# A change to a kernel

A Trainium2 kernel in Tile. Each change is traced through the code before it is run; then its result is given, and at the end why.

## The inputs

From the reference program:

~~~python
kernel_name = 'mk_prb_d2_jaxref_r8_13e44b'
~~~

The reference program's inputs, by name, type and shape:

~~~text
L0_attn_x: float32 [16, 256, 256]
L0_attn_w_qkv: float32 [256, 768]
L0_attn_w_out: float32 [256, 256]
L0_ffn_wq_gate: int32 [704, 256]
L0_ffn_s_gate: float32 [704]
L0_ffn_wq_up: int32 [704, 256]
L0_ffn_s_up: float32 [704]
L0_ffn_wq_down: int32 [256, 704]
L0_ffn_s_down: float32 [256]
L1_attn_Wq: float32 [16, 16, 16]
L1_attn_Wdkv: float32 [16, 64, 16]
L1_attn_Wuk: float32 [16, 64, 16]
L1_attn_Wuv: float32 [16, 64, 16]
L1_attn_ln_g: float32 [16, 64]
L1_attn_ln_b: float32 [16, 64]
L1_attn_Wo_h: float32 [16, 16, 16]
L1_attn_Wo: float32 [256, 256]
L1_attn_bo: float32 [256]
L1_ffn_gate_w: float32 [256, 32]
L1_ffn_wg: float32 [32, 256, 96]
L1_ffn_wu: float32 [32, 256, 96]
L1_ffn_wd: float32 [32, 96, 256]
L1_ffn_sg: float32 [256, 192]
L1_ffn_su: float32 [256, 192]
L1_ffn_sd: float32 [192, 256]
~~~

## The kernel

This version passes the check below. Parts that the changes do not touch are left out, as marked.

~~~python
from contextlib import ExitStack
import concourse.bass as bass
import concourse.tile as tile
from concourse import mybir
from concourse.bass import ds
from concourse.masks import make_identity
from concourse._compat import with_exitstack
F32 = mybir.dt.float32
F32R = mybir.dt.float32r
BF = mybir.dt.bfloat16
HP = mybir.dt.float16
I32 = mybir.dt.int32
# ... lines 13 to 15 left out
AX = mybir.AxisListType
PSUM = bass.MemoryType.PSUM
DRAM = bass.MemoryType.DRAM
P = 128
E = 256
H = 16
HID = 704
NEXP = 32
FE = 96
FS = 192
TOPK = 6
# ... lines 27 to 33 left out
ET = mybir.EngineType
# ... lines 35 to 37 left out
FIRST = 4
R0 = 3
TAIL = (0, 2, 0, 1, 0, 2, 0, 1, 2)
class Ctx:
    pass
def pause(n):
    for _ in range(n):
        yield
# ... lines 46 to 52 left out
def split_bf3(nc, pool, dst, src, tag, eng=None):
# ... lines 54 to 108 left out
        nc.gpsimd.iota(tmp, pattern=[[1, 16], [16, 8]], base=0, channel_multiplier=0)
    else:
        nc.gpsimd.iota(tmp, pattern=[[1, 128]], base=0, channel_multiplier=0)
    nc.vector.tensor_copy(natf, tmp)
    ps = psp.tile([P, 512], F32, tag="pj", name="mk_ps", bufs=7)
# ... lines 114 to 134 left out
def load_hl(nc, wp, tp, src, shape, name, parts=P):
# ... lines 136 to 151 left out
            ps = psp.tile([P, 512], F32, tag="pj", name="wq_ps", bufs=7)
# ... lines 153 to 162 left out
            ps = psp.tile([P, 512], F32, tag="pj", name="wq_ps", bufs=7)
# ... lines 164 to 191 left out
def usual(nc, tp, psp, w, flag):
# ... lines 193 to 201 left out
    ones = tp.tile([P, P], F32, name="us_ones")
# ... lines 203 to 211 left out
    ps = psp.tile([P, 512], F32, tag="pj", name="us_ps", bufs=7)
# ... lines 213 to 217 left out
    ps = psp.tile([P, 512], F32, tag="pj", name="us_ps2", bufs=7)
# ... lines 219 to 223 left out
def setup_l1(nc, wp, tp, psp, c, w):
    bm = tp.tile([P, 8], F32, name="bm")
    nc.vector.memset(bm, 1.0)
    nc.gpsimd.affine_select(out=bm, in_=bm, pattern=[[-16, 8]], compare_op=ALU.is_ge, fill=0.0, base=0, channel_multiplier=1)
    nc.gpsimd.affine_select(out=bm, in_=bm, pattern=[[16, 8]], compare_op=ALU.is_ge, fill=0.0, base=15, channel_multiplier=-1)
# ... lines 229 to 237 left out
    def rows(name):
# ... lines 239 to 267 left out
    ps = psp.tile([P, 512], F32, tag="pj", name="l1ps", bufs=7)
# ... lines 269 to 283 left out
        ps = psp.tile([P, 512], F32, tag="pj", name="l1ps", bufs=7)
# ... lines 285 to 288 left out
            ps = psp.tile([P, 512], F32, tag="pj", name="l1ps", bufs=7)
# ... lines 290 to 292 left out
            ps = psp.tile([P, 512], F32, tag="pj", name="l1ps", bufs=7)
# ... lines 294 to 296 left out
            ps = psp.tile([P, 512], F32, tag="pj", name="l1ps", bufs=7)
# ... lines 298 to 316 left out
        ps = psp.tile([P, 512], F32, tag="pj", name="l1ps", bufs=7)
# ... lines 318 to 320 left out
        ps = psp.tile([P, 512], F32, tag="pj", name="l1ps", bufs=7)
# ... lines 322 to 341 left out
class Attn:
# ... lines 343 to 345 left out
        self.sb, self.ps, self.pt, self.dr = pools
# ... lines 347 to 360 left out
            ps = self.ps.tile([P, 512], F32, tag="pj", name="S", bufs=7)
# ... lines 362 to 378 left out
        ps = self.ps.tile([P, 512], F32, tag="pj", name="mps", bufs=7)
# ... lines 380 to 392 left out
    def values(self, b, u):
# ... lines 394 to 400 left out
            ps = self.ps.tile([P, 512], F32, tag="pj", name="T", bufs=7)
# ... lines 402 to 436 left out
        if self.layer == 0:
            dst = ot.rearrange("p (j g f i) -> p g f j i", j=16, g=4, f=2)[:, hh]
# ... lines 439 to 441 left out
    def normalized(self, b):
        nc = self.nc
        ot = self.ot.pop(b)
        d = self.dr.tile([E, E], F32, tag="od", name="od")
        dn = self.dr.tile([H, E], F32, tag="dn", name="dn")
# ... lines 447 to 452 left out
        yield from pause(WAIT[0])
        den = self.sb.tile([P, 32], F32, tag="den", name="den")
        nc.sync.dma_start(den, dn.rearrange("j (a x) -> (j a) x", a=8))
        yield from pause(WAIT[1])
        nc.vector.reciprocal(den, den)
        yield from pause(WAIT[2])
        di = self.dr.tile([H, E], F32, tag="di", name="di")
# ... lines 460 to 462 left out
        yield from pause(WAIT[3])
        rd = self.sb.tile([P, 2, E], F32, tag="rdl", name="rdl")
        dv = di.rearrange("(c j) x -> c j x", c=2)
        for cc in range(2):
            nc.sync.dma_start(rd[:, cc], dv[cc].unsqueeze(1).to_broadcast([8, 16, E]))
        yield from pause(WAIT[4])
        nc.gpsimd.tensor_tensor(out=od, in0=od, in1=rd, op=ALU.mult)
# ... lines 470 to 473 left out
        yield from split_steps(nc, hi, lo, od, nc.gpsimd)
        self.od[b] = hi, lo
    def tokens(self, b, t):
        nc = self.nc
        ot = self.ot[b]
        ps = self.ps.tile([P, 512], F32, tag="pj", name="otp", bufs=7)
# ... lines 480 to 487 left out
        on = self.od[b][:, t].rearrange("p (h d) -> p h d", d=16)
        nc.vector.tensor_tensor(
            out=on.rearrange("p (c g) d -> p g c d", c=4), in0=pv[:, :, :, 0:16],
            in1=rec.unsqueeze(3).to_broadcast([P, 4, 4, 16]), op=ALU.mult,
        )
def weave(main, fill, lead=0):
    out, done = list(fill[:lead]), 0
    fill = fill[lead:]
    for n, u in enumerate(main):
        upto = len(fill) * n // len(main)
        out += fill[done:upto] + [u]
        done = upto
    return out + fill[done:]
class Line:
    def __init__(self, needs):
        self.open, self.begun, self.needs = {}, set(), needs
    def step(self):
        for key in [k for k, g in self.open.items() if next(g, self) is self]:
            del self.open[key]
    def run(self, units):
        for f, *a in units:
            name = f"{f.__name__}{f.__self__.layer}" if hasattr(f, "__self__") else f.__name__
            need = self.needs[name](*a) if name in self.needs else ()
            self.step()
            assert all(k in self.begun for k in need if k[1] >= 0), (name, a)
            while any(k in self.open for k in need):
                self.step()
            self.begun.add((name, *a))
            g = f(*a)
            if g is not None and next(g, self) is not self:
                self.open[(name, *a)] = g
    def finish(self, keep=()):
        while any(k[0] not in keep for k in self.open):
            self.step()
NEEDS = dict(
# ... lines 523 to 525 left out
    ffn_gu=lambda b, ch: [("prep_t", b)],
    raw_load=lambda b, n: [("qk", b, n)],
    v_load=lambda b: [("vproj", b), ("values0", b - 2, 7)],
    ffn_dn=lambda b: [("ffn_gu", b, 5), ("ffn_gu", b, 4)],
    maxrows0=lambda b: [("scores0", b, 7)],
    values0=lambda b, u: [("maxrows0", b)],
    normalized0=lambda b: [("values0", b, 7), ("normalized0", b - 1)],
    outproj=lambda b: [("normalized0", b), ("ffn_dn", b)],
    l1_ln=lambda b: [("outproj", b), ("ffn_dn", b), ("l1_xs", b - 1)],
# ... lines 535 to 540 stand in the diff
    sh_gu=lambda b, ch: [("l1_t", b), ("sh_dn", b - 1)],
    sh_dn=lambda b: [("sh_gu", b, 0), ("sh_gu", b, 1)],
    load=lambda b: [("l1_k", b), ("values1", b - 3, 7)],
    load_v=lambda b: [("l1_gv", b, 1), ("values1", b - 3, 7)],
    maxrows1=lambda b: [("scores1", b, 7)],
    values1=lambda b, u: [("maxrows1", b)],
    tokens1=lambda b, t: [("values1", b, 7)],
    norm_t=lambda b: [("tokens1", b, 0), ("tokens1", b, 1)],
    proj=lambda b: [("norm_t", b), ("sh_dn", b)],
)
def load_stacks(nc, q, k, qd, kd):
    for i in range(6):
        for t, d, term in ((q, qd, QT), (k, kd, KT)):
            nc.sync.dma_start(t[16 * i : 16 * i + 16], d[term[i]].rearrange("(j d) t -> d j t", d=16))
def body(tc, nc, c, w, g, general):
# ... lines 556 to 562 stand in the diff
    def pool(stack_, name, bufs=1, **kw):
        return stack_.enter_context(tc.tile_pool(name=name, bufs=bufs, reuse_waits="tile", **kw))
    ps = pool(ctx, "ps", space=PSUM)
    def pj(name):
        return ps.tile([P, 512], F32, tag="pj", name=name, bufs=7)
    wa = pool(ca, "wa")
# ... lines 569 to 572 left out
    for i in range(nst + 1):
        v = wa.tile([P, 2 * H, 32], F32, name=f"v{i}")
        nc.gpsimd.memset(v[:, :, 16:32], 1.0)
        vs.append(v)
# ... lines 577 to 579 left out
    at0 = Attn(nc, c, 0, lambda b: sets[b % nst][0], lambda b: sets[b % nst][1], lambda b: vs[b % nst], (sa, ps, pt, dr), 0.25, general)
    at1 = Attn(nc, c, 1, lambda b: sets1[b % len(sets1)][0], lambda b: sets1[b % len(sets1)][1], lambda b: vs1[b % len(sets1)], (sa, ps, pt, dr), 0.125)
    st = [dict() for _ in range(NB)]
# ... lines 583 to 585 left out
    def x_load(b):
        st[b]["xi"] = sb.tile([P, 2, E], F32, tag="xi", name="xi")
        nc.sync.dma_start(st[b]["xi"], xf[:, 2 * b : 2 * b + 2, :])
    def prep_ln(b):
        s = st[b]
        s["xn"] = sb.tile([P, 2, E], F32, tag="xn", name="xn")
        yield from layernorm(nc, sb, s["xn"], s["xi"], c, "a")
    def prep_t(b):
# ... lines 594 to 596 left out
        p_ = pj("tps")
        for k in range(2):
            for t in range(2):
                nc.tensor.transpose(p_[:, k * E + t * P : k * E + t * P + P], s["xn"][:, t, k * P : k * P + P], c.ident)
        yield
        yield from split_steps(nc, s["hi"], s["lo"], p_.rearrange("p (k x) -> p k x", k=2))
    def qk(b, n):
        s = st[b]
        d = dr.tile([3, E, E], BF, tag=f"qk{n}", name=f"qk{n}")
        s3 = sb.tile([P, 3, 2, E], BF, tag="s3", name="s3", bufs=2)
        pq = pj("pq")
# ... lines 608 to 613 left out
        yield from split_bf3(nc, sb, s3.rearrange("p t f x -> p t (f x)"), pq, "bf3")
        nc.sync.dma_start(d.rearrange("t (f p) x -> p t f x", p=P), s3)
        s[f"qk{n}"] = d
    def raw_load(b, n):
# ... lines 618 to 623 left out
    def vproj(b):
        s = st[b]
        v = sb.tile([P, 2, E], F32, tag="t2", name="vt", bufs=2)
        pv = pj("pv")
# ... lines 628 to 635 left out
        s["vd"] = dr.tile([E, E], F32, tag="vd", name="vd")
# ... lines 637 to 648 left out
    def gated(n, p_, ah, al, func_scale, up_scale):
        g = sb.tile([P, E], F32, tag="g", name="g", bufs=3)
        nc.scalar.activation(g[:n], p_[:n, 0:E], AF.Silu, scale=func_scale)
        yield
        if up_scale is None:
            nc.vector.tensor_tensor(out=g[:n], in0=p_[:n, E:512], in1=g[:n], op=ALU.mult)
# ... lines 655 to 658 left out
    def ffn_gu(b, ch):
# ... lines 660 to 676 left out
        py = pj("py")
# ... lines 678 to 689 left out
    def outproj(b):
        s = st[b]
        hi, lo = at0.od.pop(b)
        py = pj("pyo")
# ... lines 694 to 699 left out
    def l1_ln(b):
# ... lines 701 to 705 left out
    def l1_t(b):
# ... lines 707 to 710 left out
        p_ = pj("tps")
# ... lines 712 to 718 left out
    def l1_gate(b):
# ... lines 720 to 726 left out
    def l1_route(b):
# ... lines 728 to 732 left out
        sc = sb.tile([P, 2, NEXP], F32, tag="sc", name="sc")
        nc.vector.tensor_scalar(sc, pg[:, 0 : 2 * NEXP].rearrange("p (t e) -> p t e", t=2), 1.0, None, ALU.add)
        nc.vector.reciprocal(sc, sc)
        yield
        ti = sb.tile([P, 2, 8], U32, tag="ti", name="ti")
        sm = sb.tile([P, 2], F32, tag="sm", name="sm")
        tw = meta[:, 2 * b : 2 * b + 2, 8:16]
        for t in range(2):
            nc.vector.max(out=tw[:, t], in_=sc[:, t])
            nc.vector.max_index(out=ti[:, t], in_max=tw[:, t], in_values=sc[:, t])
        nc.vector.tensor_copy(meta[:, 2 * b : 2 * b + 2, 0:TOPK], ti[:, :, 0:TOPK])
        yield
        nc.vector.tensor_reduce(sm, tw[:, :, 0:TOPK], AX.X, ALU.add)
        nc.vector.tensor_scalar(sm, sm, 1e-20, None, ALU.add)
        nc.vector.reciprocal(sm, sm)
        nc.vector.tensor_tensor(out=tw, in0=tw, in1=sm.unsqueeze(2).to_broadcast([P, 2, 8]), op=ALU.mult)
        yield
        nc.sync.dma_start(xnd[b][:, :, E:ROW], meta[:, 2 * b : 2 * b + 2])
    def l1_gv(b, t):
        s = st[b]
        xn = s["xn1"]
        p_ = pj("pgv")
        tk = slice(t * P, t * P + P)
        for k in range(2):
            mm3(nc, p_[:, k * E : k * E + E], s["h1"][:, k, tk], s["l1"][:, k, tk], c.gv[0][:, k], c.gv[1][:, k], True, True)
        yield
        rs = sb.tile([P, H], F32, tag="rs1", name="rs1", bufs=2)
        pk = p_.rearrange("p (k u x) -> p k u x", k=2, u=2)
# ... lines 761 to 763 left out
        nc.vector.tensor_tensor(out=z, in0=pk[:, :, 0], in1=xn[:, t].rearrange("p (k x) -> p k x", k=2), op=ALU.mult)
        nc.vector.tensor_reduce(rs, z.rearrange("p k (h d) -> p (k h) d", d=16), AX.X, ALU.add)
        nc.vector.tensor_scalar(rs, rs, 1.0 / 64, EPS, ALU.mult, ALU.add)
        yield
        nc.gpsimd.tensor_tensor(out=rs, in0=rs, in1=c.mhalf[:, 0:H], op=ALU.pow)
        yield from pause(WPOW)
        xh = xn[:, t].rearrange("p (h d) -> p h d", d=16)
        nc.gpsimd.tensor_tensor(out=xh, in0=xh,
                                in1=rs.unsqueeze(2).to_broadcast([P, H, 16]), op=ALU.mult)
        nc.vector.tensor_tensor(out=v1, in0=v1, in1=rs.unsqueeze(2).to_broadcast([P, H, 16]), op=ALU.mult)
        yield
        nc.gpsimd.tensor_tensor(out=v1, in0=v1, in1=c.vb.rearrange("p (h d) -> p h d", d=16), op=ALU.add)
# ... lines 776 to 779 left out
    def l1_xs(b):
        s = st[b]
        s["sh"] = sa.tile([P, 2, E], F32R, tag="onh", name="xsh")
        s["sl"] = sa.tile([P, 2, E], F32R, tag="onl", name="xsl")
        p_ = pj("tps")
        for k in range(2):
            for t in range(2):
                nc.tensor.transpose(p_[:, k * E + t * P : k * E + t * P + P], s["xn1"][:, t, k * P : k * P + P], c.ident)
        yield
        yield from split_steps(nc, s["sh"], s["sl"], p_.rearrange("p (k x) -> p k x", k=2))
    def l1_k(b):
        s = st[b]
        k3 = sb.tile([P, 3, 2, E], BF, tag="s3", name="k3", bufs=2)
        kf = sb.tile([P, 2, E], F32, tag="t2", name="kf", bufs=2)
        p_ = pj("pk1")
        for k in range(2):
            mm3(nc, p_[:, k * E : k * E + E], c.mk[0][:, k], c.mk[1][:, k], s["sh"][:, k], s["sl"][:, k], True, True)
        yield
        for k in range(2):
            nc.scalar.activation(kf[:, k], p_[:, k * E : k * E + E], AF.Identity, bias=c.ab[:, k : k + 1])
        yield from split_bf3(nc, sb, k3.rearrange("p t f x -> p t (f x)"), kf.rearrange("p k x -> p (k x)"), "bf3", nc.gpsimd)
        nc.sync.dma_start(kd1[b].rearrange("t (f p) x -> p t f x", p=P), k3)
    def sh_gu(b, ch):
# ... lines 803 to 806 left out
        p_ = pj("psh")
        cols = slice(ch * FE, ch * FE + FE)
        for i in range(2):
            for k in range(2):
                mm3(nc, p_[:FE, i * E : i * E + E], c.sgu[0][:, i, k, cols], c.sgu[1][:, i, k, cols], s["h1"][:, k], s["l1"][:, k], k == 0, k == 1)
        yield
        yield from gated(FE, p_, s["sah"][:, ch], s["sal"][:, ch], 1.0, None)
    def sh_dn(b):
        s = st[b]
        p_ = pj("psd")
        for t in range(2):
            for ch in range(2):
                tk = slice(t * P, t * P + P)
                mm3(nc, p_[:, t * E : t * E + E], s["sah"][:, ch, tk], s["sal"][:, ch, tk], c.sdn[0][:, ch], c.sdn[1][:, ch], ch == 0, ch == 1)
        yield
        nc.vector.tensor_tensor(out=s["x"], in0=s["x"], in1=p_.rearrange("p (t x) -> p t x", t=2), op=ALU.add)
        yield
        nc.gpsimd.tensor_tensor(out=s["x"], in0=s["x"], in1=c.bo.unsqueeze(1).to_broadcast([P, 2, E]), op=ALU.add)
        yield
# ... lines 826 to 939 stand in the diff
            bounds_check=bound, oob_is_err=False,
        )
        if group in groups:
            tc.declare_no_dep(ins.ins, group=group, reason="every slot is written once")
        groups.setdefault(group, []).append(ins.ins)
        tc.add_to_no_dep_group(group, ins.ins)
    def after_all(ins, group, first):
        if first is None:
            for g in groups[group]:
                tc.add_manual_dep(ins, g.name, mybir.DependencyInfo(mybir.DependencyClass.Sync, mybir.DependencyReason.DATA), reason="scattered rows")
        else:
            tc.add_manual_dep(ins, first.name, mybir.DependencyInfo(mybir.DependencyClass.NoSync, mybir.DependencyReason.DATA), reason="scattered rows")
        return first or ins
    def rows(b):
        xr = s2.tile([P, 2, ROW], F32, tag="xrow", name="xrow", bufs=3)
        nc.sync.dma_start(xr, xnd[b])
        for t in range(2):
            yield
# ... lines 958 to 965 stand in the diff
    def load_v(b):
        nc.sync.dma_start(vs1[b % len(sets1)], vd1[b])
    def norm_t(b):
        p_ = pj("tps")
        on = at1.od.pop(b)
        for t in range(2):
            for k in range(2):
                nc.tensor.transpose(p_[:, k * E + t * P : k * E + t * P + P], on[:, t, k * P : k * P + P], c.ident)
# ... lines 974 to 976 left out
        yield from split_steps(nc, hi, lo, p_.rearrange("p (k x) -> p k x", k=2))
        on_[b] = hi, lo
    def proj(b):
# ... lines 980 to 982 left out
        py = pj("pyo")
# ... lines 984 to 988 left out
        nc.vector.tensor_tensor(out=xt, in0=xt, in1=py.rearrange("p (t x) -> p t x", t=2), op=ALU.add)
        yield
        nc.sync.dma_start(x2d[b], xt)
    def weights(e):
        for e2 in range(e, min(e + 2, NEXP)):
            nc.sync.dma_start(gul[:, e2, :, 0:FE].bitcast(F32), w["wg"][e2].rearrange("(k p) f -> p k f", p=P))
            nc.sync.dma_start(gul[:, e2, :, FE : 2 * FE].bitcast(F32), w["wu"][e2].rearrange("(k p) f -> p k f", p=P))
        nc.sync.dma_start(dnl[:, e : e + 2].bitcast(F32), w["wd"][e : e + 2].rearrange("e f n -> f e n"))
    def units(*lists):
        return [u for u in lists if 0 <= u[1] < NB]
    line = Line(dict(
        NEEDS,
        load=lambda b: NEEDS["load"](b) + ([("values0", NB - 1 - (NB - 1 - b) % 2, 7)] if b < 2 else [("reorder", NB - 1, 3)]),
        load_v=lambda b: NEEDS["load_v"](b) + ([("values0", NB - 1 - (NB - 1 - b) % 2, 7)] if b < 2 else [("l1_gv", NB - 1, 1)]),
    ))
    with ExitStack() as cs:
        tp = pool(cs, "setup", side="right")
# ... lines 1006 to 1011 left out
    sb = pool(cl, "sb")
    def ticks(i):
        main = []
        for u in range(8):
            main += units((at1.scores, i, u), (at1.values, i - 1 - (u < 2), (u + 6) % 8), *([(load, i + 1)] if u == 3 else []), *([(load_v, i)] if u == 4 else []))
        fill = units((at1.tokens, i - 2, 0), (at1.tokens, i - 2, 1), (norm_t, i - 2), (proj, i - 2))
        return main, fill, units((at1.maxrows, i))
    if general:
        for b in range(NB):
# ... lines 1021 to 1027 stand in the diff
                line.finish()
        first = 0
    else:
        order.enter_context(tc.manual_schedule(engines={ET.PE, ET.Activation, ET.DVE, ET.Pool, ET.SP}))
        early = {(NB, 1): [(load, 0)], (NB + 1, 1): [(at1.maxrows, 0), (load, 1)]}
        early[NB + 1, 0] = [u for u in ticks(0)[0] if u[0] is not load]
        for i in range(1, FIRST):
            main, fill, end = ticks(i)
            us = weave(main, fill) + end
            half = len(us) // 2
            early[NB + 1 + i, 0], early[NB + 1 + i, 1] = us[:half], us[half:]
        for i in range(-2, NB + 5):
            mains = [
                units(*((at0.scores, i - 1, u) for u in range(8))),
# ... lines 1042 to 1048 stand in the diff
            ]
            for half, (main, fill) in enumerate(zip(mains, fills)):
                line.run(weave(main + early.get((i, half), []), fill))
        line.finish(("scores1", "maxrows1", "values1", "tokens1", "norm_t", "proj"))
        order.close()
        order.enter_context(tc.manual_schedule(engines={ET.PE, ET.Activation, ET.DVE, ET.Pool}))
        first = FIRST
    cl.close()
# ... lines 1057 to 1072 stand in the diff
        for b in range(NB):
            for f, *a in ((load,), (load_v,), *((at1.scores, u) for u in range(8)), (at1.maxrows,), *((at1.values, u) for u in range(8)), (at1.tokens, 0), (at1.tokens, 1),
                          (norm_t,), (proj,)):
                line.run([(f, b, *a)])
                line.finish()
# ... lines 1078 to 1091 stand in the diff
    order.close()
    ca.close()
    ce = ExitStack()
    order.enter_context(tc.manual_schedule(engines={ET.PE} if general else {ET.PE, ET.Activation, ET.DVE}))
    wh = pool(ce, "w3")
    s3 = pool(ce, "s3", 2)
    guh = wh.tile([P, NEXP, 2, 2 * FE], F32R, name="guh")
    dnh = wh.tile([FE, NEXP, E], F32R, name="dnh")
    def split_w(e):
        for hi, lo in ((guh[:, e], gul[:, e]), (dnh[:, e], dnl[:, e])):
            nc.scalar.copy(hi, lo.bitcast(F32))
            nc.vector.tensor_tensor(out=lo, in0=lo.bitcast(F32), in1=hi.bitcast(F32), op=ALU.subtract)
    mt = {}
    G = 4
    def fetch(i):
# ... lines 1107 to 1109 left out
        ins = nc.sync.dma_start(xg, xs_d[i * P : (i + G) * P, :].rearrange("(g p) e -> p g e", p=P)).ins
        mt["first"] = after_all(ins, "x", mt.get("first"))
        _, er = nc.values_load_multi_w_load_instructions(
            te_row[0:1, i : i + G], engines=[ET.PE], min_val=0, max_val=min(i + G - 1, NEXP - 1),
            skip_runtime_bounds_check_because="the tile's expert is clamped on chip, and no tile comes before its expert's number",
        )
        d6 = s3.tile([P, G, TOPK], F32, tag="d6", name="d6")
        d1 = s3.tile([P, G], F32, tag="d1", name="d1")
        di = s3.tile([P, G], I32, tag="di", name="di", bufs=6)
        eq = s3.tile([P, G, TOPK], F32, tag="eq", name="eq")
        nc.vector.tensor_tensor(out=eq, in0=xg[:, :, E : E + TOPK], in1=te_bc[:, i : i + G].unsqueeze(2).to_broadcast([P, G, TOPK]), op=ALU.is_equal)
        nc.vector.tensor_tensor(out=d6, in0=eq, in1=rk.unsqueeze(1).to_broadcast([P, G, TOPK]), op=ALU.mult)
        nc.vector.tensor_reduce(d1, d6, AX.X, ALU.add)
        nc.vector.tensor_tensor(out=di, in0=d1, in1=xg[:, :, E + TOPK], op=ALU.add)
        wt = s3.tile([P, G], F32, tag="wt", name="wt", bufs=6)
        nc.vector.tensor_tensor(out=d6, in0=eq, in1=xg[:, :, E + 8 : E + 8 + TOPK], op=ALU.mult)
        nc.vector.tensor_reduce(wt, d6, AX.X, ALU.add)
        for g in range(G):
            mt[i + g] = dict(x=xg[:, g], er=er[g], di=di[:, g : g + 1], w=wt[:, g : g + 1])
    def transpose_x(i):
        s = mt[i]
        p_ = pj("tp")
        for k in range(2):
            nc.tensor.transpose(p_[:, k * P : k * P + P], s["x"][:, k * P : k * P + P], c.ident)
        s["hi"] = s3.tile([P, 2, P], F32R, tag="mh", name="mh")
        s["lo"] = s3.tile([P, 2, P], F32R, tag="ml", name="ml")
        split_hl(nc, s["hi"], s["lo"], p_[:, 0:E].rearrange("p (k t) -> p k t", k=2))
    def gate_up(i):
        s = mt[i]
        pg = pj("pg")
        for k in range(2):
            mm3(nc, pg[:, 0 : 2 * FE], s["hi"][:, k], s["lo"][:, k], guh[:, ds(s["er"], 1), k, :], gul[:, ds(s["er"], 1), k, :], k == 0, k == 1)
        s["a"] = s3.tile([P, FE], F32, tag="a", name="a")
        nc.scalar.activation(s["a"], pg[:, 0:FE], AF.Silu)
        nc.vector.tensor_tensor(out=s["a"], in0=pg[:, FE : 2 * FE], in1=s["a"], op=ALU.mult)
# ... lines 1145 to 1151 left out
    def down(i):
        s = mt.pop(i)
        py = pj("py")
        mm3(nc, py[:, 0:E], s["ah"], s["al"], dnh[:, ds(s["er"], 1), :], dnl[:, ds(s["er"], 1), :], True, True)
        y = s3.tile([P, E], F32, tag="my", name="my", bufs=6)
        nc.scalar.activation(y, py[:, 0:E], AF.Copy, scale=s["w"])
        scatter(y, s["di"], y_d, TOPK * T - 1, "y")
    for i in range(-8, NTL + 2):
        if 0 <= i + 6 < NEXP:
            split_w(i + 6)
        for f, j in ((fetch, i + 8), (transpose_x, i + 2), (gate_up, i + 1), (transpose_a, i), (down, i - 1)):
# ... lines 1163 to 1168 stand in the diff
    for b in range(NB):
        xt = s4.tile([P, 2, E], F32, tag="xt", name="xt")
        nc.sync.dma_start(xt, x2d[b])
        for t in range(2):
# ... lines 1173 to 1179 stand in the diff
                for r in range(TOPK + 1):
                    nc.tensor.matmul(p_[:, 0:E], lhsT=c.ident, rhs=yt[:, r] if r < TOPK else xt[:, t], start=r == 0, stop=r == TOPK)
                nc.scalar.copy(xt[:, t], p_[:, 0:E])
            else:
                eng = (nc.vector, nc.gpsimd)[who]
# ... lines 1185 to 1190 stand in the diff
    ctx: ExitStack, tc: tile.TileContext,
    x, w_qkv, w_out, wq_gate, s_gate, wq_up, s_up, wq_down, s_down,
    Wq, Wdkv, Wuk, Wuv, ln_g, ln_b, Wo_h, Wo, bo,
    gate_w, wg, wu, wd, sg, su, sd, out, dbg=None,
):
    nc = tc.nc
    w = dict(w_qkv=w_qkv, w_out=w_out, wq_gate=wq_gate, s_gate=s_gate, wq_up=wq_up, s_up=s_up, wq_down=wq_down,
             s_down=s_down, Wq=Wq, Wdkv=Wdkv, Wuk=Wuk, Wuv=Wuv, ln_g=ln_g, ln_b=ln_b, Wo_h=Wo_h, Wo=Wo, bo=bo,
             gate_w=gate_w, wg=wg, wu=wu, wd=wd, sg=sg, su=su, sd=sd)
    g = Ctx()
    NB = g.NB = x.shape[0]
    NT = g.NT = NB * 2
    NTL = g.NTL = NT * TOPK + NEXP
    T = g.T = NT * P
    g.xf = x.rearrange("b s e -> (b s) e").rearrange("(t p) e -> p t e", p=P)
    g.of = out.rearrange("b s e -> (b s) e").rearrange("(t p) e -> p t e", p=P)
    c = Ctx()
    cp = ctx.enter_context(tc.tile_pool(name="const", bufs=1))
    g.dr = ctx.enter_context(tc.tile_pool(name="dram", bufs=2, space=DRAM))
    dk = ctx.enter_context(tc.tile_pool(name="dkeep", bufs=1, space=DRAM))
    g.x1d, g.x2d = ([dk.tile([P, 2, E], F32, name=f"{n}{b}") for b in range(NB)] for n in ("x1d", "x2d"))
    g.xnd = [dk.tile([P, 2, ROW], F32, name=f"xnd{b}") for b in range(NB)]
    g.vd1 = [dk.tile([P, 2, H, 32], F32, name=f"vd1_{b}") for b in range(NB)]
    g.qd1, g.kd1 = ([dk.tile([3, E, E], BF, name=f"{n}{b}") for b in range(NB)] for n in ("qd1_", "kd1_"))
    g.xs_d = dk.tile([NTL * P, ROW], F32, name="xs_d")
    g.y_d = dk.tile([TOPK * T, E], F32, name="y_d")
# ... lines 1217 to 1224 stand in the diff
    with ExitStack() as cs:
        psp = cs.enter_context(tc.tile_pool(name="ps0", bufs=2, space=PSUM))
        tp = cs.enter_context(tc.tile_pool(name="setup0", bufs=1))
        consts(nc, cp, psp, c)
        usual(nc, tp, psp, w, flag)
        masks(nc, cp, tp, psp, c)
        tokid = tp.tile([P, NT], I32, name="tokid")
# ... lines 1232 to 1237 stand in the diff
    with branch.Else():
        body(tc, nc, c, w, g, True)
_INS = ['L0_attn_x', 'L0_attn_w_qkv', 'L0_attn_w_out', 'L0_ffn_wq_gate', 'L0_ffn_s_gate', 'L0_ffn_wq_up', 'L0_ffn_s_up',
        'L0_ffn_wq_down', 'L0_ffn_s_down', 'L1_attn_Wq', 'L1_attn_Wdkv', 'L1_attn_Wuk', 'L1_attn_Wuv', 'L1_attn_ln_g',
        'L1_attn_ln_b', 'L1_attn_Wo_h', 'L1_attn_Wo', 'L1_attn_bo', 'L1_ffn_gate_w', 'L1_ffn_wg', 'L1_ffn_wu', 'L1_ffn_wd',
        'L1_ffn_sg', 'L1_ffn_su', 'L1_ffn_sd']
_OUTS = [((16, 256, 256), 'float32')]
def kernel(**inputs):
# ... lines 1246 to 1248 left out
    from concourse import mybir as _mybir
    from concourse.bass_utils import run_bass_kernel_spmd as _run
    nc = _bacc.Bacc("TRN2", target_bir_lowering=False, num_devices=1)
    arrays, args = {}, []
    for name in _INS:
        a = _np.ascontiguousarray(inputs[name])
        arrays[f"in_{name}_dram"] = a
        args.append(nc.dram_tensor(f"in_{name}_dram", a.shape, _mybir.dt.from_np(a.dtype), kind="ExternalInput").ap())
    for i, (shape, dtype) in enumerate(_OUTS):
        dt = _mybir.dt.from_np(_np.dtype(dtype))
        args.append(nc.dram_tensor(f"out_{i}_dram", shape, dt, kind="ExternalOutput").ap())
# ... lines 1260 to 1264 left out
~~~

## The check

Each version is built for the chip and then run in the instruction-level simulator with its race detector on. The run must end, and the outputs must be finite and agree with the reference within bounds. A version can fail by a data race, a semaphore race, a deadlock, NaN or inf, wrong values, a read of memory that it has not written, or a refusal by the build. The simulator fills memory that was never written with NaN and refuses most reads of bytes that still belong to an earlier tile. Tile gives a tile its slot at its first write; tiles of one tag take their slots in the order in which the code first writes them, while other ready work may be reordered; a deadlock over slots is found when the kernel is built.

## Change 1, to the kernel above

~~~diff
--- before.py
+++ after.py
@@ -535,6 +535,8 @@
     l1_t=lambda b: [("l1_ln", b), ("sh_gu", b - 1, 1), ("l1_gate", b - 1)],
     l1_gate=lambda b: [("l1_t", b)],
     l1_route=lambda b: [("l1_gate", b)],
+    count=lambda b: [("l1_route", b)],
+    rows=lambda b: [("place", b)],
     l1_gv=lambda b, t: [("l1_t", b), ("l1_gv", b - 1, 1), ("l1_xs", b - 1)],
     l1_xs=lambda b: [("l1_gv", b, 0), ("l1_gv", b, 1)],
     l1_k=lambda b: [("l1_xs", b)],
@@ -556,7 +558,7 @@
     NB, NT, NTL, T = g.NB, g.NT, g.NTL, g.T
     xf, of, dr = g.xf, g.of, g.dr
     x1d, x2d, xnd, vd1, qd1, kd1, xs_d, y_d = g.x1d, g.x2d, g.xnd, g.vd1, g.qd1, g.kd1, g.xs_d, g.y_d
-    meta, slots, pads, te_row, te_bc, rk = g.meta, g.slots, g.pads, g.te_row, g.te_bc, g.rk
+    meta, slots, pads, rk = g.meta, g.slots, g.pads, g.rk
     NX = 2 if general else 5
     nst = 1 if general else 2
     ctx, ca, cl, order = ExitStack(), ExitStack(), ExitStack(), ExitStack()
@@ -826,114 +828,93 @@
         yield
         nc.sync.dma_start(x1d[b], s["x"])
         st[b] = None
-    used = [0]
-    def room(shape, dtype=F32):
-        n = 1
-        for x_ in shape:
-            n *= x_
-        words = n // 2 if dtype == BF else n
-        t_ = space[:, used[0] : used[0] + words].bitcast(dtype)
-        used[0] += words
-        if len(shape) == 2:
-            t_ = t_.rearrange("p (a b) -> p a b", a=shape[0])
-        elif len(shape) == 3:
-            t_ = t_.rearrange("p (a b c) -> p a b c", a=shape[0], b=shape[1])
-        return t_
-    def route_units(psp):
-        r = Ctx()
-        def iota(n, step, base, mult):
-            ti = room([n], I32)
-            nc.gpsimd.iota(ti, pattern=[[step, n]], base=base, channel_multiplier=mult)
-            tf = room([n])
-            nc.vector.tensor_copy(tf, ti)
-            return tf
-        def constants():
-            r.ie = iota(NEXP, 1, 0, 0)
-            r.pcol = iota(1, 1, 0, 1)
-            r.tau = iota((NTL + P - 1) // P, P, 0, 1)
-            ti = room([TOPK], I32)
-            nc.gpsimd.iota(ti, pattern=[[1, TOPK]], base=0, channel_multiplier=0)
-            nc.vector.tensor_scalar(rk, ti, float(T), None, ALU.mult)
-            r.before, r.ones = room([P], BF), room([P], BF)
-            nc.vector.memset(r.ones, 1.0)
-            nc.gpsimd.affine_select(out=r.before, in_=r.ones, pattern=[[1, P]], compare_op=ALU.is_ge, fill=0.0, base=-1, channel_multiplier=-1)
-            r.t6 = room([NT, TOPK])
-            nc.vector.tensor_copy(r.t6, meta[:, :, 0:TOPK])
-            r.oh = room([NT, TOPK, NEXP], BF)
-            r.mf, r.sl, r.tot = room([NT, NEXP]), room([NT, NEXP]), room([NT, NEXP])
-            r.mb = room([NT, NEXP], BF)
-            r.run = room([NT + 1, NEXP])
-            r.pick = [room([NT, NEXP]) for _ in range(2)]
-            r.sf = room([NT, TOPK])
-        def onehot(k):
-            nc.vector.tensor_tensor(
-                out=r.oh[:, :, k], in0=r.t6[:, :, k : k + 1].to_broadcast([P, NT, NEXP]),
-                in1=r.ie.unsqueeze(1).to_broadcast([P, NT, NEXP]), op=ALU.is_equal,
-            )
-        def members():
-            nc.vector.tensor_reduce(r.mf, r.oh.rearrange("p t r e -> p t e r"), AX.X, ALU.add)
-            nc.vector.tensor_copy(r.mb, r.mf)
-        def counts():
-            mb, sl, tot = (x_.rearrange("p t e -> p (t e)") for x_ in (r.mb, r.sl, r.tot))
-            for a in range(0, NT * NEXP, 512):
-                n = min(512, NT * NEXP - a)
-                for lhs, dst in ((r.before, sl), (r.ones, tot)):
-                    p_ = psp()
-                    nc.tensor.matmul(p_[:, :n], lhsT=lhs, rhs=mb[:, a : a + n], start=True, stop=True)
-                    nc.vector.tensor_copy(dst[:, a : a + n], p_[:, :n])
-            nc.vector.memset(r.run[:, 0], 0.0)
-            for t in range(NT):
-                nc.vector.tensor_tensor(out=r.run[:, t + 1], in0=r.run[:, t], in1=r.tot[:, t], op=ALU.add)
-        def bases():
-            cnt = r.cnt = r.run[:, NT]
-            ni = room([NEXP], I32)
-            r.ntl, r.incl, r.one32, r.base = (room([NEXP]) for _ in range(4))
-            nc.vector.tensor_scalar(ni, cnt, 127.0, None, ALU.add)
-            nc.vector.tensor_single_scalar(ni, ni, 7, op=ALU.arith_shift_right)
-            nc.vector.tensor_copy(r.ntl, ni)
-            nc.vector.tensor_scalar(r.ntl, r.ntl, 1.0, None, ALU.max)
-            nc.vector.memset(r.one32, 1.0)
-            nc.vector.tensor_tensor_scan(out=r.incl, data0=r.one32, data1=r.ntl, initial=0.0, op0=ALU.mult, op1=ALU.add)
-            nc.vector.tensor_tensor(out=r.base, in0=r.incl, in1=r.ntl, op=ALU.subtract)
-            nc.vector.tensor_scalar(r.base, r.base, 128.0, None, ALU.mult)
-            nc.vector.tensor_tensor(out=r.sl, in0=r.sl, in1=r.run[:, 0:NT], op=ALU.add)
-            nc.vector.tensor_tensor(out=r.sl, in0=r.sl, in1=r.base.unsqueeze(1).to_broadcast([P, NT, NEXP]), op=ALU.add)
-        def picks(k):
-            nc.vector.tensor_tensor(out=r.pick[k % 2], in0=r.oh[:, :, k], in1=r.sl, op=ALU.mult)
-            nc.vector.tensor_reduce(r.sf[:, :, k], r.pick[k % 2], AX.X, ALU.add)
-            if k == TOPK - 1:
-                nc.vector.tensor_copy(slots, r.sf.rearrange("p t r -> p (t r)"))
-        def padding():
-            npad, rest, rinc, end, tl, hd, g = (room([NEXP]) for _ in range(7))
-            nc.vector.scalar_tensor_tensor(out=npad, in0=r.ntl, scalar=128.0, in1=r.cnt, op0=ALU.mult, op1=ALU.subtract)
-            nc.vector.tensor_scalar(rest, npad, -1.0, 128.0, ALU.mult, ALU.add)
-            nc.vector.tensor_tensor_scan(out=rinc, data0=r.one32, data1=rest, initial=0.0, op0=ALU.mult, op1=ALU.add)
-            nc.vector.tensor_tensor(out=rinc, in0=rinc, in1=rest, op=ALU.subtract)
-            nc.vector.tensor_scalar(end, r.incl[:, NEXP - 1 : NEXP].to_broadcast([P, NEXP]), 128.0, None, ALU.mult)
-            nc.vector.tensor_tensor(out=tl, in0=rinc, in1=npad, op=ALU.subtract)
-            nc.vector.tensor_tensor(out=tl, in0=tl, in1=end, op=ALU.add)
-            nc.vector.tensor_tensor(out=hd, in0=r.base, in1=r.cnt, op=ALU.add)
-            nc.vector.tensor_scalar(g, npad, r.pcol, None, ALU.is_gt)
-            nc.vector.tensor_tensor(out=hd, in0=hd, in1=tl, op=ALU.subtract)
-            nc.vector.tensor_tensor(out=hd, in0=hd, in1=g, op=ALU.mult)
-            nc.vector.tensor_tensor(out=hd, in0=hd, in1=tl, op=ALU.add)
-            nc.vector.tensor_scalar(pads, hd, r.pcol, None, ALU.add)
-        def experts():
-            ntc = (NTL + P - 1) // P
-            te, tei, g = room([ntc]), room([ntc], I32), room([NEXP])
-            for k in range(ntc):
-                nc.vector.tensor_scalar(g, r.incl, r.tau[:, k : k + 1], 0.0, ALU.is_le, ALU.add, accum_out=te[:, k : k + 1])
-            nc.vector.tensor_scalar(te, te, float(NEXP - 1), None, ALU.min)
-            nc.vector.tensor_copy(tei, te)
-            te_f = dr.tile([ntc, P], F32, tag="te_f", name="te_f")
-            te_i = dr.tile([ntc, P], I32, tag="te_i", name="te_i")
-            for k in range(ntc):
-                nc.sync.dma_start(te_f[k].rearrange("(p o) -> p o", o=1), te[:, k : k + 1])
-                nc.sync.dma_start(te_i[k].rearrange("(p o) -> p o", o=1), tei[:, k : k + 1])
-            nc.sync.dma_start(te_row, te_i.rearrange("k p -> (k p)")[0:NTL].rearrange("(o n) -> o n", o=1))
-            nc.sync.dma_start(te_bc, te_f.rearrange("k p -> (k p)")[0:NTL].rearrange("(o n) -> o n", o=1).broadcast_to([P, NTL]))
-        return [lambda f=f, a=a: f(*a) for f, *a in (
-            (constants,), *((onehot, k) for k in range(TOPK)), (members,), (counts,), (bases,), *((picks, k) for k in range(TOPK)), (padding,), (experts,))]
+    def onehot(b, pool_, tag, **kw):
+        oh = pool_.tile([P, E], F32, tag=tag, name="oh", **kw).bitcast(BF)[:, 0 : 2 * TOPK * NEXP]
+        oh = oh.rearrange("p (t r e) -> p t r e", t=2, r=TOPK)
+        nc.vector.tensor_tensor(
+            out=oh, in0=meta[:, 2 * b : 2 * b + 2, 0:TOPK].unsqueeze(3).to_broadcast([P, 2, TOPK, NEXP]),
+            in1=g.ie.unsqueeze(1).unsqueeze(1).to_broadcast([P, 2, TOPK, NEXP]), op=ALU.is_equal,
+        )
+        return oh
+    def count(b):
+        oh = onehot(b, sb, "g", bufs=3)
+        yield
+        m = sb.tile([P, NEXP], BF, tag="members", name="members")
+        with nc.allow_low_precision(reason="counts of up to 12 are exact"):
+            nc.vector.tensor_reduce(m, oh.rearrange("p t r e -> p e (t r)"), AX.X, ALU.add)
+        nc.vector.tensor_tensor(out=g.count, in0=g.count, in1=m, op=ALU.add)
+    def bases():
+        r = g.r = Ctx()
+        for name in ("ntl", "incl", "one32", "base", "cnt"):
+            setattr(r, name, s2.tile([P, NEXP], F32, name="r_" + name))
+        p_ = pj("cps")
+        nc.tensor.matmul(p_[:, 0:NEXP], lhsT=g.ones, rhs=g.count, start=True, stop=True)
+        nc.vector.tensor_copy(r.cnt, p_[:, 0:NEXP])
+        ni = s2.tile([P, NEXP], I32, name="r_ni")
+        nc.vector.tensor_scalar(ni, r.cnt, 127.0, None, ALU.add)
+        nc.vector.tensor_single_scalar(ni, ni, 7, op=ALU.arith_shift_right)
+        nc.vector.tensor_copy(r.ntl, ni)
+        nc.vector.tensor_scalar(r.ntl, r.ntl, 1.0, None, ALU.max)
+        nc.vector.memset(r.one32, 1.0)
+        nc.vector.tensor_tensor_scan(out=r.incl, data0=r.one32, data1=r.ntl, initial=0.0, op0=ALU.mult, op1=ALU.add)
+        nc.vector.tensor_tensor(out=r.base, in0=r.incl, in1=r.ntl, op=ALU.subtract)
+        nc.vector.tensor_scalar(r.base, r.base, 128.0, None, ALU.mult)
+        nc.vector.memset(g.count, 0.0)
+    def place(b):
+        oh = onehot(b, s2, "oh", bufs=2)
+        m = s2.tile([P, 2, NEXP], BF, tag="members", name="members", bufs=2)
+        with nc.allow_low_precision(reason="counts of up to 6 are exact"):
+            nc.vector.tensor_reduce(m, oh.rearrange("p t r e -> p t e r"), AX.X, ALU.add)
+        p_ = pj("place")
+        for t in range(2):
+            a = p_[:, t * NEXP : (t + 1) * NEXP]
+            nc.tensor.matmul(a, lhsT=g.before, rhs=m[:, t], start=True, stop=False)
+            if t:
+                nc.tensor.matmul(a, lhsT=g.ones, rhs=m[:, 0], start=False, stop=False)
+            nc.tensor.matmul(a, lhsT=g.ones, rhs=g.count, start=False, stop=True)
+        yield
+        sl = s2.tile([P, 2, NEXP], F32, tag="sl", name="sl")
+        nc.vector.tensor_tensor(out=sl, in0=p_[:, 0 : 2 * NEXP].rearrange("p (t e) -> p t e", t=2),
+                                in1=g.r.base.unsqueeze(1).to_broadcast([P, 2, NEXP]), op=ALU.add)
+        for t in range(2):
+            nc.vector.tensor_tensor(out=g.count, in0=g.count, in1=m[:, t], op=ALU.add)
+        pick = s2.tile([P, 2, TOPK, NEXP], F32, tag="pick", name="pick")
+        nc.vector.tensor_tensor(out=pick, in0=oh, in1=sl.unsqueeze(2).to_broadcast([P, 2, TOPK, NEXP]), op=ALU.mult)
+        sf = s2.tile([P, 2, TOPK], F32, tag="sf", name="sf")
+        nc.vector.tensor_reduce(sf, pick, AX.X, ALU.add)
+        nc.vector.tensor_copy(slots[:, 2 * b * TOPK : (2 * b + 2) * TOPK], sf.rearrange("p t r -> p (t r)"))
+    def padding():
+        r = g.r
+        npad, rest, rinc, end, tl, hd, x_ = (s2.tile([P, NEXP], F32, name=f"r_p{i}") for i in range(7))
+        nc.vector.scalar_tensor_tensor(out=npad, in0=r.ntl, scalar=128.0, in1=r.cnt, op0=ALU.mult, op1=ALU.subtract)
+        nc.vector.tensor_scalar(rest, npad, -1.0, 128.0, ALU.mult, ALU.add)
+        nc.vector.tensor_tensor_scan(out=rinc, data0=r.one32, data1=rest, initial=0.0, op0=ALU.mult, op1=ALU.add)
+        nc.vector.tensor_tensor(out=rinc, in0=rinc, in1=rest, op=ALU.subtract)
+        nc.vector.tensor_scalar(end, r.incl[:, NEXP - 1 : NEXP].to_broadcast([P, NEXP]), 128.0, None, ALU.mult)
+        nc.vector.tensor_tensor(out=tl, in0=rinc, in1=npad, op=ALU.subtract)
+        nc.vector.tensor_tensor(out=tl, in0=tl, in1=end, op=ALU.add)
+        nc.vector.tensor_tensor(out=hd, in0=r.base, in1=r.cnt, op=ALU.add)
+        nc.vector.tensor_scalar(x_, npad, g.pcol, None, ALU.is_gt)
+        nc.vector.tensor_tensor(out=hd, in0=hd, in1=tl, op=ALU.subtract)
+        nc.vector.tensor_tensor(out=hd, in0=hd, in1=x_, op=ALU.mult)
+        nc.vector.tensor_tensor(out=hd, in0=hd, in1=tl, op=ALU.add)
+        nc.vector.tensor_scalar(pads, hd, g.pcol, None, ALU.add)
+    def experts():
+        ntc = (NTL + P - 1) // P
+        te, tei, x_ = s2.tile([P, ntc], F32, name="r_te"), s2.tile([P, ntc], I32, name="r_tei"), s2.tile([P, NEXP], F32, name="r_x")
+        for k in range(ntc):
+            nc.vector.tensor_scalar(x_, g.r.incl, g.tau[:, k : k + 1], 0.0, ALU.is_le, ALU.add, accum_out=te[:, k : k + 1])
+        nc.vector.tensor_scalar(te, te, float(NEXP - 1), None, ALU.min)
+        nc.vector.tensor_copy(tei, te)
+        yield
+        te_f = dr.tile([ntc, P], F32, tag="te_f", name="te_f")
+        te_i = dr.tile([ntc, P], I32, tag="te_i", name="te_i")
+        for k in range(ntc):
+            nc.sync.dma_start(te_f[k].rearrange("(p o) -> p o", o=1), te[:, k : k + 1])
+            nc.sync.dma_start(te_i[k].rearrange("(p o) -> p o", o=1), tei[:, k : k + 1])
+        yield from pause(8)
+        nc.sync.dma_start(te_row, te_i.rearrange("k p -> (k p)")[0:NTL].rearrange("(o n) -> o n", o=1))
+        nc.sync.dma_start(te_bc, te_f.rearrange("k p -> (k p)")[0:NTL].rearrange("(o n) -> o n", o=1).broadcast_to([P, NTL]))
     def scatter(src, idx, dst, bound, group):
         ins = nc.gpsimd.indirect_dma_start(
             out=dst, out_offset=bass.IndirectOffsetOnAxis(ap=idx, axis=0), in_=src, in_offset=None,
@@ -958,8 +939,8 @@
             for r in range(TOPK):
                 n = (2 * b + t) * TOPK + r
                 scatter(xr[:, t], slots[:, n : n + 1], xs_d, NTL * P - 1, "x")
-        for e in range(2 * b, 2 * b + 2):
-            for z in range(e, NEXP, NB * 2):
+        for e in range(2 * b - 2, 2 * b + 2 if b == NB - 1 else 2 * b):
+            for z in range(max(e, 0), NEXP if e >= 0 else 0, NB * 2):
                 scatter(xz, pads[:, z : z + 1], xs_d, NTL * P - 1, "x")
     def load(b):
         load_stacks(nc, *sets1[b % len(sets1)], qd1[b], kd1[b])
@@ -1021,7 +1002,7 @@
             for f, *a in (
                 (x_load,), (prep_ln,), (prep_t,), (qk, 0), (qk, 1), (vproj,), (raw_load, 0), (raw_load, 1), *((reorder, h) for h in range(4)), (v_load,),
                 *((ffn_gu, ch) for ch in range(6)), (ffn_dn,), *((at0.scores, u) for u in range(8)), (at0.maxrows,), *((at0.values, u) for u in range(8)),
-                (at0.normalized,), (outproj,), (l1_ln,), (l1_t,), (l1_gate,), (l1_gv, 0), (l1_gv, 1), (l1_route,), (l1_xs,), (l1_k,),
+                (at0.normalized,), (outproj,), (l1_ln,), (l1_t,), (l1_gate,), (l1_gv, 0), (l1_gv, 1), (l1_route,), (count,), (l1_xs,), (l1_k,),
                 (sh_gu, 0), (sh_gu, 1), (sh_dn,),
             ):
                 line.run([(f, b, *a)])
@@ -1042,7 +1023,7 @@
                 units(*(x for u in range(8) for x in ((at0.values, i - 2, u), *([(reorder, i, u // 2)] if u % 2 else [])))),
             ]
             fills = [
-                units((at0.normalized, i - 3), (x_load, i + 2), (raw_load, i, 0), (sh_gu, i - 5, 0), (ffn_gu, i, 0), (sh_gu, i - 5, 1), (ffn_gu, i, 1), (raw_load, i, 1),
+                units((at0.normalized, i - 3), (x_load, i + 2), (raw_load, i, 0), (sh_gu, i - 5, 0), (ffn_gu, i, 0), (sh_gu, i - 5, 1), (ffn_gu, i, 1), (count, i - 5), (raw_load, i, 1),
                       (ffn_gu, i, 2), (l1_t, i - 4), (ffn_gu, i, 3), (v_load, i - 1), (ffn_gu, i, 4), (l1_gv, i - 4, 0), (ffn_gu, i, 5), (l1_gv, i - 4, 1)),
                 units((at0.maxrows, i - 1), (prep_t, i + 1), (sh_dn, i - 5), (l1_gate, i - 4), (qk, i + 1, 0), (l1_route, i - 4), (qk, i + 1, 1), (outproj, i - 3),
                       (l1_xs, i - 4), (vproj, i + 1), (ffn_dn, i), (prep_ln, i + 2), (l1_k, i - 4), (l1_ln, i - 3)),
@@ -1057,16 +1038,17 @@
     wr = pool(ctx, "w3r", side="right")
     gul = wr.tile([P, NEXP, 2, 2 * FE], F32R, name="gul")
     dnl = wr.tile([FE, NEXP, E], F32R, name="dnl")
-    space = gul.rearrange("p e k f -> p (e k f)")
+    te_row = wr.tile([1, NTL], I32, name="te_row")
+    te_bc = wr.tile([P, NTL], F32, name="te_bc")
     s2 = pool(ca, "s2")
     xz = s2.tile([P, ROW], F32, name="xz")
     nc.gpsimd.memset(xz, 0.0)
     nc.gpsimd.memset(xz[:, E : E + TOPK], -1.0)
     nc.gpsimd.memset(xz[:, E + TOPK : E + TOPK + 1], 1048576.0)
-    route = [(f,) for f in route_units(lambda: pj("cps"))]
-    more = [(rows, b) for b in range(NB)], [(weights, e) for e in range(0, NEXP, 2)]
+    more = [[(bases,)] + [(place, b) for b in range(2)] + [x_ for b in range(NB) for x_ in units((rows, b), (place, b + 2))]]
+    more[0][4:4] = [(padding,), (experts,)]
+    more.append([(weights, e) for e in range(0, NEXP, 2)])
     if general:
-        line.run(route)
         for us in more:
             line.run(us)
         line.finish()
@@ -1078,14 +1060,10 @@
     else:
         for i in range(first, NB + 3):
             main, fill, end = ticks(i)
-            if i < first + R0:
-                n = (len(route) + first + R0 - i - 1) // (first + R0 - i)
-                fill, route = fill + route[:n], route[n:]
-            else:
-                left = max(1, NB - i)
-                for us in more:
-                    n = (len(us) + left - 1) // left
-                    fill, us[:n] = fill + us[:n], []
+            left = max(1, NB - i)
+            for us in more:
+                n = (len(us) + left - 1) // left
+                fill, us[:n] = fill + us[:n], []
             n = 4 if i < NB else 2
             line.run(main[:n] + weave(main[n:], fill) + end)
         line.finish()
@@ -1163,6 +1141,7 @@
             if 0 <= j < NTL:
                 f(j)
     order.close()
+    order.enter_context(tc.manual_schedule(engines={ET.PE, ET.Activation, ET.DVE, ET.Pool, ET.SP}))
     ce.close()
     s4 = pool(ctx, "s4", 3)
     after = None
@@ -1173,7 +1152,7 @@
             yt = s4.tile([P, TOPK, E], F32, tag="yt", name="yt", bufs=6)
             r0 = (2 * b + t) * P
             ins = nc.sync.dma_start(yt, y_d.rearrange("(r t) e -> t r e", r=TOPK)[r0 : r0 + P]).ins
-            after = after_all(ins, "y", after)
+            after = after or after_all(ins, "y", None)
             who = TAIL[(2 * b + t) % len(TAIL)]
             if who == 2:
                 p_ = pj("sum")
@@ -1185,6 +1164,7 @@
                 for r in range(TOPK):
                     eng.tensor_tensor(out=xt[:, t], in0=xt[:, t], in1=yt[:, r], op=ALU.add)
         nc.sync.dma_start(of[:, 2 * b : 2 * b + 2], xt)
+    order.close()
     ctx.close()
 @with_exitstack
 def kernel_body(
@@ -1217,8 +1197,6 @@
     g.meta = cp.tile([P, NT, 16], F32, name="meta")
     g.slots = cp.tile([P, NT * TOPK], I32, name="slots")
     g.pads = cp.tile([P, NEXP], I32, name="pads")
-    g.te_row = cp.tile([1, NTL], I32, name="te_row")
-    g.te_bc = cp.tile([P, NTL], F32, name="te_bc")
     g.rk = cp.tile([P, TOPK], F32, name="rk")
     flag = cp.tile([1, 1], I32, name="flag")
     c.w2 = [cp.tile([P, 2, E], F32R, name=f"w2_{i}") for i in range(2)]
@@ -1232,6 +1210,20 @@
         nc.gpsimd.iota(tokid, pattern=[[P, NT]], base=0, channel_multiplier=1)
         nc.gpsimd.memset(g.meta[:, :, TOPK + 1], 0.0)
         nc.gpsimd.tensor_copy(g.meta[:, :, TOPK], tokid)
+        def iota(n, step, base, mult):
+            ti, tf = tp.tile([P, n], I32, name="io"), cp.tile([P, n], F32, name="iof")
+            nc.gpsimd.iota(ti, pattern=[[step, n]], base=base, channel_multiplier=mult)
+            nc.gpsimd.tensor_copy(tf, ti)
+            return tf
+        g.ie, g.pcol, g.tau = iota(NEXP, 1, 0, 0), iota(1, 1, 0, 1), iota((NTL + P - 1) // P, P, 0, 1)
+        g.before, g.ones = (cp.tile([P, P], BF, name=n) for n in ("before", "ones"))
+        nc.gpsimd.memset(g.ones, 1.0)
+        nc.gpsimd.affine_select(out=g.before, in_=g.ones, pattern=[[1, P]], compare_op=ALU.is_ge, fill=0.0, base=-1, channel_multiplier=-1)
+        ti = tp.tile([P, TOPK], I32, name="rki")
+        nc.gpsimd.iota(ti, pattern=[[1, TOPK]], base=0, channel_multiplier=0)
+        nc.gpsimd.tensor_scalar(g.rk, ti, float(T), None, ALU.mult)
+        g.count = cp.tile([P, NEXP], BF, name="count")
+        nc.gpsimd.memset(g.count, 0.0)
     short = nc.values_load(flag[0:1, 0:1], min_val=0, max_val=1, skip_runtime_bounds_check_because="a comparison's result")
     with tc.If(short != 0) as branch:
         body(tc, nc, c, w, g, False)
~~~

### Trace

1. The diff, in order.
 - NEEDS gains `count` (after `l1_route`) and `rows` (after `place`).
 - `te_row`, `te_bc` leave `g` and become tiles of the right-side pool `wr`.
 - The `room`/`route_units` scheme over `gul` is removed. `onehot`, `count`, `bases`, `place`, `padding`, `experts` replace it, with tags "g" and "members" in `sb`, tags "oh", "members", "sl", "pick", "sf" and named tiles in `s2`, and PSUM tag "pj".
 - `rows` scatters padding one batch later.
 - The general unit list and the fast path's fills gain `count`.
 - `more` is rebuilt; the R0 branch goes.
 - The tail enters a manual schedule that includes SP, and `after` is set once.
 - Setup gains `iota` (tiles "io" in `tp`, "iof" in `cp`), `before`, `ones`, "rki" and "count".

2. NEEDS and the order of units. Could `count(b)` read `meta` before `l1_route(b)` fills it? `run` steps while any needed key is open, and the needed key must be in `begun`. With `(l1_route, i - 4)` in trip i and `(count, i - 5)` in trip i, batch 0 is routed in trip 4 and counted in trip 5; batch 15 is routed in trip 19 and counted in trip 20, the last trip of `range(-2, NB + 5)`. Order holds.

3. Count arithmetic. `g.count` is bf16. Does it round? A partition holds 32 tokens (NT = 32) and each picks an expert at most once, so an entry stays at or below 32, an exact bf16 integer. The sum over 128 partitions is made by a matmul with `g.ones` into fp32 PSUM. Members per batch are at most 2. The reductions to bf16 stand under `allow_low_precision`. No rounding.

4. `onehot` shape. The tile is [P, 256] F32, bitcast to 512 bf16, cut to 2*6*32 = 384. The views fit. Tag "g" is shared with `gated`'s tile of the same shape, bufs=3.

5. `place` between units. `place` yields once, and adds to `g.count` after the yield. Does `place(1)` read a stale count? `place(0)` stops at its yield. `run` for the next unit calls `self.step()` first, which drives `place(0)` to its end, so both `g.count` adds are traced before `place(1)` traces its matmuls. For t = 1 the extra `g.ones` x `m[:, 0]` matmul supplies tile 0's members. The group for t = 0 is closed (three-step flags, start then stop) before the group for t = 1 starts in the same bank; the Trainium skill's PSUM page says a new first matmul clears bits and not data, so tile 0's columns survive. Correct.

6. `bases`. It reads the full count, copies it to `r.cnt`, then `memset(g.count, 0.0)`. The matmul's read is before the memset in program order, and Tile tracks the pair. `line.finish` keeps only attention units, so every `count` has ended before it.

7. `more[0]` is bases, place 0, place 1, rows 0, then the inserted padding and experts at index 4, then place 2, rows 1, and so on. `rows(0)` has `range(-2, 0)`, where the inner range ends at 0, so `pads` is not read. `rows(1)` covers e = 0, 1, after `padding`. `rows(15)` covers e = 28 to 31. Every expert column from 0 to 31 is covered once. Closed.

8. Moved `te_row`, `te_bc`: written by the DMAs in `experts`, into tiles of `wr`, then read in `fetch` under those same names in `body`. The old const tiles have no remaining printed reader. The writers exist.

9. Tail. The first y load takes Sync edges to all y scatters; later loads lose the NoSync edge. With ET.SP in the manual schedule, the SP issue order is the code order, so later loads are issued behind the wait of the first. Closed for the printed lines.

10. Setup engine checks. `affine_select`, `iota`, `memset`, `tensor_copy` and `tensor_scalar` on Pool touch only SBUF. `g.rk` is now written in setup, before either body.

11. Setup slots. The helper has `ti, tf = tp.tile([P, n], I32, name="io"), cp.tile([P, n], F32, name="iof")`, and is called three times: `iota(NEXP, 1, 0, 0)`, `iota(1, 1, 0, 1)`, `iota((NTL + P - 1) // P, P, 0, 1)`. NTL = 32*6 + 32 = 224, so the last has n = 2. `cp` is `tc.tile_pool(name="const", bufs=1)`. No tag is given. Are these three tiles or one slot? The default tag comes from the name, and tiles of one tag share `bufs` slots, here one slot, sized to the largest (32 fp32, 128 bytes). Elsewhere permanent tiles get separate names: `name=f"v{i}"`, `name=f"w2_{i}"`, `"r_" + name`, `f"r_p{i}"`, and `name=n` for `before` and `ones`. Only `iof` repeats.

12. Run by hand. Call 1: `g.ie` takes the single "iof" slot at its `tensor_copy`. Call 2: `g.pcol` makes its first write, and needs the slot, which is free only after the last access of `g.ie`. That access is in `onehot`, called from `count(b)` and `place(b)` inside `body`, under `tc.If(short != 0)` or its Else. Those blocks come after the setup in the code. So `pcol`'s write waits for readers in a block behind it. Call 3 likewise: `tau` needs `pcol` released, and `pcol` is read in `padding`.

13. Could the wait be met by reordering? `padding` reads `g.pcol` while `place(15)` still reads `g.ie` after it. With one slot the `ie` readers must all end before `pcol` is written, but `padding` is traced before `place(2)`. The DVE order in the manual schedule puts `padding` ahead of the later `place` reads, so the cycle closes there too. The "io" tiles share one slot in `tp` as well, but each is last read by the copy that follows it; only the "iof" set lives on.

14. Weighing. The arithmetic, ordering and index changes close. The shared "iof" slot is met on every schedule, and before any run, since slot cycles are found when the kernel is built. The forecast is a deadlock over the slot of tag "iof" in the const pool. A space refusal is less likely: the added const bytes are about offset by the 896-byte `te_bc` row that left, and the `s2` growth total cannot be formed against omitted lines.

Verdict before the run: it deadlocks (chance of passing: 9 in 100).

### Result

The version deadlocked.

~~~text
DeadlockException: Deadlock detected!
Tile io_260 (needed by I-262, InstIota from kernel.py::1215) is waiting for a slot of tag 'io' (without tag= or offset=, a tile's tag is its name) of pool 'setup0' (bufs=1); all of that tag's slots are held by io_256.
Tile iof_257 (needed by I-259, InstTensorCopy from kernel.py::1216) is waiting for a slot of tag 'iof' (without tag= or offset=, a tile's tag is its name) of pool 'const' (bufs=1); all of that tag's slots are held by iof_253.
If the tiles on a line above must be live at the same time, raise bufs= for their tag or give some of them another tag.
  line 1252, in kernel: with _tile.TileContext(nc) as tc:
~~~

## Trying a fix

Steps 11 and 12 found this fault: iof_257, needed by the InstTensorCopy of line 1216, waits for the one 'const' slot held by iof_253. The io_260 line follows from it: io_256 is held until that blocked copy reads it. Each "iof" tile needs its own tag.

~~~diff
--- before.py
+++ after.py
@@ -1212,5 +1212,5 @@
         nc.gpsimd.tensor_copy(g.meta[:, :, TOPK], tokid)
         def iota(n, step, base, mult):
-            ti, tf = tp.tile([P, n], I32, name="io"), cp.tile([P, n], F32, name="iof")
+            ti, tf = tp.tile([P, n], I32, name="io"), cp.tile([P, n], F32, name=f"iof{n}")
             nc.gpsimd.iota(ti, pattern=[[step, n]], base=base, channel_multiplier=mult)
             nc.gpsimd.tensor_copy(tf, ti)
~~~

The three calls have n = 32, 1 and 2, so the const pool gets three tags and no copy waits for a later reader. Each "io" tile is then freed by its own copy. The added cost is two small const slots. What remains is what the build had not yet reached, such as the order of the tail's manual schedule. The printed lines show no cycle there, so a pass is likely. Chance of passing: 80 in 100.

The patched version passed the check.

The pass confirms that separate tags for the three float tiles clear both lines of the message, and that no second fault in space or tail order was hidden behind them; the patched version was not run on a chip. It cures the fault at the price of two small const slots and gives up no part of the change. The scratch `name="io"` still repeats, which is harmless, and `bufs=3` on a common "iof" tag would be another place to mend.

## Why change 1 failed

Without `tag=`, a tile's tag is its name, and a pool built with `bufs=1` gives a tag whose tiles pass no `bufs=` of their own one slot, handed on only after the last access of the tile that holds it. Before the change `route_units` cut these constants out of `space` through `room`, at separate offsets of one tile, so no two of them needed the same slot.

On a chip. The build stops while the instructions are being ordered, so no program exists and nothing reaches a chip.

The trace in hindsight. Steps 11 and 12 decided it: one untagged name, `bufs=1`, three long-lived tiles, readers in a later block. Step 12 even names the stuck write, `pcol`'s.

Step 5's "three-step flags" fits only t = 1; the group of t = 0 has two matmuls, which changes nothing. Step 14 counts one row of 896 bytes as leaving the const pool where two left, since `te_row` also takes its bytes on every partition; both were moved to pool `wr`, not dropped.

The pass of the patched version settles, for the check, the doubts over counting, order and space.

To carry over. When a helper that creates tiles without a tag is called several times, check whether its tile names differ per call; if a repeated name has more results live at once than its tag has slots, the first write of a later tile waits for an earlier tile's last reader, and the build deadlocks where that reader can only come after the write.
